# A change to a kernel

A Trainium2 kernel in Tile for eight cores. Each change is traced through the code before it is run; then its result is given, and at the end why.

## The inputs

From the reference program:

~~~python
kernel_name = 'mk_decoder_preln_d1_seqx_r4_af5845'
~~~

The reference program's inputs, by name, type and shape, before any split over the cores:

~~~text
x: bfloat16 [8, 112, 1024]
ctx_4096: bfloat16 [8, 375, 1024]
L0_attn_W_in: bfloat16 [4096, 1024]
L0_attn_conv_w: bfloat16 [2048, 4]
L0_attn_conv_b: bfloat16 [2048]
L0_attn_W_x: bfloat16 [96, 2048]
L0_attn_W_dt: bfloat16 [2048, 64]
L0_attn_b_dt: bfloat16 [2048]
L0_attn_A_log: bfloat16 [2048, 16]
L0_attn_D: bfloat16 [2048]
L0_attn_W_out: bfloat16 [1024, 2048]
L0_ffn_router_weight: bfloat16 [64, 1024]
L0_ffn_router_bias: bfloat16 [64]
L0_ffn_expert_bias: bfloat16 [64, 1024]
~~~

## The kernel

This version passes the check below.

~~~python
import concourse.bass as bass
import concourse.tile as tile
from concourse import mybir
from concourse.masks import make_identity
BF = mybir.dt.bfloat16
F32 = mybir.dt.float32
A = mybir.AluOpType
ACT = mybir.ActivationFunctionType
AX = mybir.AxisListType
ET = mybir.EngineType
RG = [list(range(8))]
ALL = ("core_a", "core_b", "hbm")
L = 112
H = 1024
N = 16
LK = 375
GR = [(0, 2), (2, 3), (5, 3)]
def input_shard_spec():
    return {
        "ctx_4096": (ALL, None, None),
        "L0_attn_conv_w": (ALL, None),
        "L0_attn_conv_b": (ALL,),
        "L0_attn_W_x": (None, ALL),
        "L0_attn_W_dt": (ALL, None),
        "L0_attn_b_dt": (ALL,),
        "L0_attn_A_log": (ALL, None),
        "L0_attn_D": (ALL,),
        "L0_attn_W_out": (None, ALL),
    }
def kernel(tc, ins, outs):
    nc = tc.nc
    with (
        tc.sbuf_pool(name="const", bufs=1) as cp,
        tc.sbuf_pool(name="work", bufs=2) as wp,
        tc.sbuf_pool(name="big", bufs=1) as bigp,
        tc.psum_pool(name="pm", bufs=2) as pm,
        tc.psum_pool(name="py", bufs=2) as py,
        tc.psum_pool(name="pb", bufs=2) as pb,
        tc.tile_pool(name="dram", bufs=1, space=bass.MemoryType.DRAM) as dp,
        tc.manual_schedule(engines={ET.Activation, ET.PE, ET.DVE, ET.Pool, ET.SP}),
    ):
        body(tc, nc, ins, outs[0], cp, wp, bigp, pm, py, pb, dp)
def body(tc, nc, ins, out, cp, wp, bigp, pm, py, pb, dp):
    x, ctx = ins["x"], ins["ctx_4096"]
    W_in, W_x, W_dt, W_out = (ins["L0_attn_" + k] for k in ("W_in", "W_x", "W_dt", "W_out"))
    V, P, T, SY = nc.vector, nc.gpsimd, nc.tensor, nc.sync
    S = nc.scalar
    pid = SY.partition_id()
    def mt(shape, dt, name):
        return pm.tile(shape, dt, tag="m", name=name)
    def bt(shape, dt, name):
        return pb.tile(shape, dt, tag="b", name=name)
    def yt(shape, dt, name):
        return py.tile(shape, dt, tag="y", name=name)
    def flat(ap):
        return ap.rearrange("p a b -> p (a b)")
    xl = [wp.tile([L, N * L], BF, tag="bd", name="xl%d" % b, bufs=6)[:, 0:H] for b in range(5)]
    for b in range(2):
        S.dma_start(out=xl[b], in_=x[b, :, :])
    S.preload_act_table_set("natural_log_exp_and_others")
    wraw = bigp.tile([128, 4, H], BF, name="wraw", offset=22528)
    for i, off in enumerate((0, 128)):
        SY.dma_start(out=wraw[:, i, :], in_=W_in[bass.ds(pid * 256 + off, 128), :])
    wx = cp.tile([96, 256], BF, name="wx")
    SY.dma_start(out=wx[:], in_=W_x[:, :])
    for b in range(2, 5):
        SY.dma_start(out=xl[b], in_=x[b, :, :])
    wdt = cp.tile([128, 2, 64], BF, name="wdt")
    SY.dma_start(out=wdt[:], in_=W_dt[:, :].rearrange("(c p) r -> p c r", p=128))
    xown = cp.tile([L, H], BF, name="xown")
    SY.dma_start(out=xown[:], in_=x[bass.ds(pid, 1), :, :].rearrange("b l h -> (b l) h"))
    hTa = wp.tile([128, 5, 8 * L], BF, tag="da", name="hTa", bufs=3)
    worw = wp.tile([128, 8, 256], BF, tag="da", name="worw", bufs=3)
    for i, off in enumerate((2048, 2176)):
        SY.dma_start(out=wraw[:, 2 + i, :], in_=W_in[bass.ds(pid * 256 + off, 128), :])
    SY.dma_start(out=worw[:], in_=W_out[:, :].rearrange("(c p) d -> p c d", p=128))
    ident = cp.tile([128, 128], BF, name="ident")
    make_identity(nc, ident[:])
    mhalf = cp.tile([128, 1], F32, name="mhalf")
    V.memset(mhalf[:], -0.5)
    ones = cp.tile([1, 336], BF, name="ones")
    V.memset(ones[:], 1.0)
    eps6 = cp.tile([128, 1], F32, name="eps6")
    V.memset(eps6[:], 1e-6)
    eps5 = cp.tile([128, 1], F32, name="eps5")
    V.memset(eps5[:], 1e-5)
    alog = cp.tile([128, 2, N], BF, name="alog")
    P.dma_start(out=alog[:], in_=ins["L0_attn_A_log"][:, :].rearrange("(c p) n -> p c n", p=128))
    cw = cp.tile([128, 2, 4], BF, name="cw")
    P.dma_start(out=cw[:], in_=ins["L0_attn_conv_w"][:, :].rearrange("(c p) k -> p c k", p=128))
    cb = cp.tile([128, 2], BF, name="cb")
    P.dma_start(out=cb[:], in_=ins["L0_attn_conv_b"][:].rearrange("(c p) -> p c", p=128))
    dvec = cp.tile([128, 2], BF, name="dvec")
    P.dma_start(out=dvec[:], in_=ins["L0_attn_D"][:].rearrange("(c p) -> p c", p=128))
    bdt = cp.tile([1, 256], BF, name="bdt")
    P.dma_start(out=bdt[:], in_=ins["L0_attn_b_dt"][:].unsqueeze(0))
    xpad = cp.tile([128, 2, 8, 115], BF, name="xpad")
    V.memset(xpad[:, :, :, 0:3], 0.0)
    G = cp.tile([96, 96], BF, name="G")
    cdiag = cp.tile([128, 2, 4, 128], BF, name="cdiag")
    ddiag = cp.tile([128, 2, 128], BF, name="ddiag")
    aneg = cp.tile([128, 2, N], F32, name="aneg")
    dvf = cp.tile([128, 2], F32, name="dvf")
    cbf = cp.tile([128, 2], F32, name="cbf")
    hT = bigp.tile([128, 8, 8 * L], BF, name="hT", offset=0)
    hTv = hT[:].rearrange("p b (k l) -> p b k l", k=8)
    winT = bigp.tile([128, 8, 512], BF, name="winT", offset=14336)
    wxT = cp.tile([128, 2, 96], BF, name="wxT")
    wdtT = cp.tile([64, 256], BF, name="wdtT")
    u = cp.tile([128, 2, 8, L], BF, name="u")
    sg = cp.tile([128, 2, 8, L], BF, name="sg")
    ysb = [cp.tile([128, 8, L], BF, name="ysb%d" % c) for c in range(2)]
    yall = [cp.tile([128, 8, L], BF, name="yall%d" % c) for c in range(2)]
    cscr = dp.tile([8, N, L], BF, name="cscr")
    bscr = [dp.tile([L, N * L], BF, name="bscr%d" % i) for i in range(3)]
    def win_part(c, eng):
        pt = bt([128, 8, 128], BF, "wtp%d" % c)
        for k in range(8):
            T.transpose(pt[:, k, :], wraw[:, c, k * 128 : (k + 1) * 128], ident[:])
        if eng is V:
            V.tensor_copy(winT[:, :, c * 128 : (c + 1) * 128], pt[:])
        else:
            S.copy(winT[:, :, c * 128 : (c + 1) * 128], pt[:])
    def stats(src, name):
        st = wp.tile([128, 2, 6], F32, tag="st", name=name)
        n = src.shape[0]
        for j in range(2):
            V.bn_stats(st[0:n, j, :], src[:, j * 512 : (j + 1) * 512])
        mv = wp.tile([128, 2], F32, tag="mv", name=name + "mv", bufs=3)
        V.bn_aggr(mv[0:n, :], st[0:n].rearrange("p a b -> p (a b)"))
        return mv
    def rstd_of(mv, name):
        ve = wp.tile([L, 1], F32, tag="ve", name=name + "e")
        V.tensor_scalar(ve[:], mv[0:L, 1:2], 1e-5, None, A.add)
        r = wp.tile([L, 1], F32, tag="rs", name=name, bufs=3)
        P.tensor_tensor(r[:], ve[:], mhalf[0:L, 0:1], A.pow)
        return r
    def h_transpose(h, pt):
        for k in range(8):
            T.transpose(pt[:, k, :], h[:, k * 128 : (k + 1) * 128], ident[0:L, 0:L])
    zz = cp.tile([128, 512], BF, name="zz")
    V.memset(zz[:], 0.0)
    def warm(n, cols):
        t = bt([128, 512], F32, "warm")
        for i in range(n):
            T.matmul(t[:, 0:cols], zz[:, 0:128], zz[:, 0:cols], start=True, stop=True)
    sv = {}
    def proj(ps, col, rhs, n):
        for k in range(8):
            T.matmul(ps, winT[:, k, col * 128 : (col + 1) * 128], rhs(k), start=(k == 0), stop=(k == 7))
    def rhs_of(gi):
        b0, nb = GR[gi]
        if gi < 2:
            return lambda k: hTav[:, b0 : b0 + nb, k, :]
        return lambda k: hTv[:, b0 : b0 + nb, k, :]
    def u_proj(gi, c, evac):
        u_mm(gi, c)
        u_ev(gi, c, evac)
    def u_mm(gi, c):
        b0, nb = GR[gi]
        ps = (mt if gi == 2 else yt)([128, nb, L], F32, "xp")
        proj(ps[:], c, rhs_of(gi), nb * L)
        sv["xp%d" % c] = ps
    def u_ev(gi, c, evac):
        b0, nb = GR[gi]
        ps = sv["xp%d" % c]
        dst = xpad[:, c, b0 : b0 + nb, 3:115]
        if evac is V:
            V.tensor_copy(dst, ps[:])
        else:
            S.copy(dst, ps[:])
    def u_conv(gi, c, fn):
        b0, nb = GR[gi]
        pc = mt([128, nb, L], F32, "cv")
        for j in range(4):
            T.matmul(pc[:], cdiag[:, c, j, :], xpad[:, c, b0 : b0 + nb, j : j + L], start=(j == 0), stop=(j == 3))
        if fn is None:
            sv["cv%d" % c] = pc
        else:
            S.activation(u[:, c, b0 : b0 + nb, :], pc[:], fn, bias=cbf[:, c : c + 1])
    ssm = [None, None, None]
    def head_x(gi, eng=None):
        b0, nb = GR[gi]
        px = mt([96, nb * L], F32, "ssmp")
        for c in range(2):
            T.matmul(px[:], wxT[:, c, :], flat(u[:, c, b0 : b0 + nb, :]), start=(c == 0), stop=(c == 1))
        sm = wp.tile([96, nb * L], BF, tag="smine", name="smine")
        (S.copy if eng is None else eng.tensor_copy)(sm[:], px[:])
        every = wp.tile([96, 8, nb * L], BF, tag="ssm", name="ssm%d" % gi)
        with tc.collective(replica_groups=RG, shared_outs=[every[:]], sems=1, stream="x%d" % (gi % 2)) as cc:
            (rs,) = cc.sems
            inc = cc.remote_dma_broadcast_einops(every[:], sm[:], remote_sem=rs, repeat="R p f -> S p R f")
            cc.wait_inc(rs, inc, acquire=[every[:]])
        ssm[gi] = every
    def rstd(mv, eng):
        r = wp.tile([L, 1], F32, tag="rs", name="lnr", bufs=3)
        if eng is S:
            S.activation(r[:], mv[0:L, 1:2], ACT.Ln, bias=eps5[0:L, :])
            S.activation(r[:], r[:], ACT.Exp, scale=-0.5)
            return r
        ve = wp.tile([L, 1], F32, tag="ve", name="lnre")
        V.tensor_scalar(ve[:], mv[0:L, 1:2], 1e-5, None, A.add)
        P.tensor_tensor(r[:], ve[:], mhalf[0:L, 0:1], A.pow)
        return r
    def normed(src, mv, r):
        h = wp.tile([L, H], BF, tag="h", name="h", bufs=3)
        V.tensor_scalar(h[:], src, mv[0:L, 0:1], r[:], A.subtract, A.mult)
        return h
    hTav = hTa[:].rearrange("p b (k l) -> p b k l", k=8)
    def h_tr(h, b, full):
        pt = mt([128, 8, L], BF, "hlp")
        h_transpose(h, pt)
        if full:
            S.copy(hTav[:, b, :, :], pt[:])
        else:
            S.copy(hTav[:, b, 0:4, :], pt[:, 0:4, :])
            V.tensor_copy(hTav[:, b, 4:8, :], pt[:, 4:8, :])
    P.memset(G[:], 0.0)
    P.memset(G[0:64, 0:64], 1.0 / 64.0)
    P.memset(G[0:96, 64:96], 1.0 / 16.0)
    for lo, base, cm in ((64, -64, 1), (64, 79, -1), (80, -80, 1)):
        P.affine_select(
            G[:, lo : lo + 16], G[:, lo : lo + 16], pattern=[[0, 16]], compare_op=A.is_ge, fill=0.0, base=base,
            channel_multiplier=cm,
        )
    P.tensor_copy(cbf[:], cb[:])
    cwf = cp.tile([128, 2, 4], F32, name="cwf")
    P.tensor_copy(cwf[:], cw[:])
    P.tensor_copy(dvf[:], dvec[:])
    def mk_cdiag(c):
        for j in range(4):
            V.tensor_scalar(cdiag[:, c, j, :], ident[:], cwf[:, c, j : j + 1], None, A.mult)
    bdiag = {}
    dt_ready = set()
    cbc = {}
    dts = [None] * 3
    dtuTs = [None] * 3
    def st0(gi):
        b0, nb = GR[gi]
        px = (bt if gi == 0 else mt)([96, nb * L], F32, "px")
        for r in range(8):
            T.matmul(px[:], ident[0:96, 0:96], ssm[gi][:, r, :], start=(r == 0), stop=(r == 7))
        sq = wp.tile([96, nb * L], BF, tag="sq", name="sq")
        S.activation(sq[:], px[:], ACT.Square)
        sv["px"], sv["sq"] = px, sq
    def st1p(gi):
        b0, nb = GR[gi]
        pv = (bt if gi == 0 else mt)([96, nb * L], F32, "pvar")
        T.matmul(pv[:], G[:], sv["sq"][:], start=True, stop=True)
        sv["pv"] = pv
    def st1a(gi):
        b0, nb = GR[gi]
        pv = sv["pv"]
        rs = wp.tile([96, nb * L], F32, tag="rms", name="rms", bufs=1)
        S.activation(rs[:], pv[:], ACT.Ln, bias=eps6[0:96, :])
        S.activation(rs[:], rs[:], ACT.Exp, scale=-0.5)
        sv["rs"] = rs
    def st1b(gi):
        b0, nb = GR[gi]
        rs = sv["rs"]
        nT = wp.tile([96, 3, L], BF, tag="nT", name="nT")
        V.tensor_tensor(flat(nT[:, 0:nb, :]), sv["px"][:], rs[:], A.mult)
        sv["nT"] = nT
        dts[gi] = wp.tile([128, 2, 3, L], F32, tag="dt", name="dt%d" % gi)
        dtuTs[gi] = wp.tile([L, 2, 3, 128], BF, tag="dtuT", name="dtuT%d" % gi)
    def st2(gi):
        b0, nb = GR[gi]
        nT = sv["nT"]
        SY.dma_start(out=cscr[b0 : b0 + nb, :, :].rearrange("b n l -> n b l"), in_=nT[80:96, 0:nb, :])
        if gi > 0:
            for bb in range(nb):
                full = bscr[bb][:, :]
                d = bass.AP(full.tensor, full.offset, [[L, N], [N * L + 1, L], [1, 1]])
                with nc.allow_non_contiguous_dma("diag"):
                    SY.dma_start(out=d, in_=nT[64:80, bb, :].unsqueeze(2))
        for bb in range(nb):
            b = b0 + bb
            cbt = wp.tile([128, N * L], BF, tag="cbc", name="cbc%d" % b, bufs=6)
            sv["spl"] = SY.dma_start(out=cbt[:], in_=cscr[b, :, :].rearrange("n l -> (n l)").partition_broadcast(128)).ins
            cbc[b] = cbt
            bd = wp.tile([L, N * L], BF, tag="bd", name="bd%d" % b, bufs=6)
            if gi > 0:
                SY.dma_start(out=bd[:], in_=bscr[bb][:, :])
            bdiag[b] = bd
    def b_local():
        pt = yt([L, 2, 96], BF, "btok")
        for bb in range(2):
            T.transpose(pt[:, bb, :], sv["nT"][:, bb, :], ident[0:96, 0:96])
        bt1 = wp.tile([L, 2, N], BF, tag="bt1", name="bt1", bufs=1)
        S.copy(bt1[:], pt[:, :, 64:80])
        for bb in range(2):
            P.affine_select(
                bdiag[bb][:].rearrange("p (n l) -> p n l", n=N), bt1[:, bb, :].unsqueeze(2).broadcast_to([L, N, L]),
                pattern=[[0, N], [-1, L]], compare_op=A.is_equal, fill=0.0, base=0, channel_multiplier=1,
            )
    def st3(gi, c, tag=None):
        b0, nb = GR[gi]
        pd = (tag or mt)([128, nb * L], F32, "dtp")
        T.matmul(pd[:], wdtT[:, c * 128 : (c + 1) * 128], flat(sv["nT"][0:64, 0:nb, :]), start=True, stop=False)
        T.matmul(pd[:], bdt[0:1, c * 128 : (c + 1) * 128], ones[0:1, 0 : nb * L], start=False, stop=True)
        sv["pd%d" % c] = pd
    def st3a(gi, c):
        nb = GR[gi][1]
        e = wp.tile([128, nb * L], F32, tag="spe", name="spe")
        S.activation(e[:], sv["pd%d" % c][:], ACT.Exp)
        S.activation(e[:], e[:], ACT.Ln, bias=1.0)
        sv["e%d" % c] = e
    def st4(gi, c):
        b0, nb = GR[gi]
        dv = flat(dts[gi][:, c, 0:nb, :])
        V.scalar_tensor_tensor(dv, sv["pd%d" % c][:], 30.0, sv["e%d" % c][:], A.max, A.min)
        du = wp.tile([128, 3, L], BF, tag="du", name="du")
        V.tensor_tensor(flat(du[:, 0:nb, :]), dv, flat(u[:, c, b0 : b0 + nb, :]), A.mult)
        sv["du%d" % c] = du
        dt_ready.add((gi, c))
    def st5(gi, c, eng=None):
        b0, nb = GR[gi]
        pu = (mt if gi else yt)([L, nb, 128], BF, "dup")
        for bb in range(nb):
            T.transpose(pu[:, bb, :], sv["du%d" % c][:, bb, :], ident[:])
        (S.copy if eng is None else eng.tensor_copy)(dtuTs[gi][:, c, 0:nb, :], pu[:])
    gp = {}
    def gate_half(c, q, hh):
        if hh == 0:
            gp[(c, q)] = mt([128, 4, L], F32, "gp")
        ps = gp[(c, q)]
        for k in range(4 * hh, 4 * hh + 4):
            T.matmul(
                ps[:], winT[:, k, (2 + c) * 128 : (3 + c) * 128], hTv[:, 4 * q : 4 * q + 4, k, :],
                start=(k == 0), stop=(k == 7),
            )
    def silu_win(aps):
        S.preload_act_table_set("silu_and_others")
        if aps is None:
            for c in range(2):
                S.activation(u[:, c, 5:8, :], sv["cv%d" % c][:], ACT.Silu, bias=cbf[:, c : c + 1])
        for ap in aps or []:
            v = ap.rearrange("p c b l -> p c (b l)")
            S.activation(v, v, ACT.Silu)
        S.preload_act_table_set("natural_log_exp_and_others")
    def win_part_late(c):
        pt = mt([128, 8, 128], BF, "wtp%d" % c)
        for k in range(8):
            T.transpose(pt[:, k, :], wraw[:, c, k * 128 : (k + 1) * 128], ident[:])
        V.tensor_copy(winT[:, :, c * 128 : (c + 1) * 128], pt[:])
    def late_gate(c):
        yo = flat(ysb[c][:, 0:5, :])
        V.tensor_tensor(yo, yo, flat(sg[:, c, 0:5, :]), A.mult)
    womine = cp.tile([128, 2, H], BF, name="womine")
    def wout_tr(c):
        pt = mt([128, 8, 128], BF, "wop")
        for k in range(8):
            T.transpose(pt[:, k, :], worw[:, k, c * 128 : (c + 1) * 128], ident[:])
        V.tensor_copy(womine[:, c, :], flat(pt[:]))
    woT = bigp.tile([128, 8, 2 * H], BF, name="woT", offset=0)
    def wout_send():
        with tc.collective(replica_groups=RG, shared_outs=[woT[:]], sems=1, stream="h") as cc:
            (rs,) = cc.sems
            inc = cc.remote_dma_broadcast_einops(
                woT[:], womine[:].rearrange("p c h -> p (c h)"), remote_sem=rs, repeat="R p f -> S p R f",
            )
            cc.wait_inc(rs, inc, acquire=[woT[:]])
    cx = cp.tile([128, 3, H], BF, name="cx")
    rw = cp.tile([64, H], BF, name="rw")
    eb = cp.tile([64, H], BF, name="eb")
    rbb = cp.tile([L, 64], BF, name="rbb")
    ctxT = cp.tile([128, 8, LK], BF, name="ctxT")
    rwT = cp.tile([128, 8, 64], BF, name="rwT")
    KC = (128, 128, 119)
    def ctx_load():
        SY.dma_start(out=cx[:, 0:2, :], in_=ctx[0, 0:256, :].rearrange("(c p) h -> p c h", p=128))
        SY.dma_start(out=cx[0:119, 2, :], in_=ctx[0, 256:375, :])
        SY.dma_start(out=rw[:], in_=ins["L0_ffn_router_weight"][:, :])
        SY.dma_start(out=eb[:], in_=ins["L0_ffn_expert_bias"][:, :])
        SY.dma_start(out=rbb[:], in_=ins["L0_ffn_router_bias"][:].partition_broadcast(L))
    nones = cp.tile([128, 128], BF, name="nones")
    cen = {}
    def center_mm(t, n, name):
        pc = mt([128, n], F32, name)
        for k in range(8):
            T.matmul(pc[:], nones[:], t[:, k, :], start=(k == 0), stop=(k == 7))
        cen[name] = [t, n, pc]
    def center_ev(name):
        t, n, pc = cen[name]
        cm = cp.tile([128, n], BF, name=name + "m")
        S.copy(cm[:], pc[:])
        cen[name].append(cm)
    def center_fin(name):
        t, n, pc, cm = cen[name]
        V.tensor_tensor(t[:], t[:], cm[:].unsqueeze(1).broadcast_to([128, 8, n]), A.add)
    cxp = {}
    def ctx_mm(k):
        cxp[k] = mt([128, 2, 384], BF, "cxp")
        for i in range(2):
            for r, n in enumerate(KC):
                T.transpose(
                    cxp[k][:, i, r * 128 : r * 128 + n], cx[0:n, r, (k + i) * 128 : (k + i + 1) * 128], ident[0:n, 0:n]
                )
    def ctx_ev(k):
        S.copy(ctxT[:, k : k + 2, :], cxp[k][:, :, 0:LK])
    def rw_mm():
        cxp["rw"] = mt([128, 8, 64], BF, "rwp")
        for k in range(8):
            T.transpose(cxp["rw"][:, k, :], rw[:, k * 128 : (k + 1) * 128], ident[0:64, 0:64])
    def rw_ev():
        S.copy(rwT[:], cxp["rw"][:])
    zt = wp.tile([L, N * L], BF, tag="bd", name="zt", bufs=6)
    V.memset(zt[:], 0.0)
    V.memset(nones[:], -1.0 / 1024.0)
    def ev_h(b, pt, eng):
        (S.copy if eng is S else V.tensor_copy)(hTav[:, b, :, :], pt[:])
    def tr_h(h, b):
        pt = mt([128, 8, L], BF, "hlp")
        h_transpose(h, pt)
        return pt
    warm(12, 512)
    mv0 = stats(xl[0], "ln0")
    r0 = rstd(mv0, S)
    S.activation(aneg[:], alog[:], ACT.Exp)
    mv1 = stats(xl[1], "ln1")
    r1_ = rstd(mv1, S)
    h0 = normed(xl[0], mv0, r0)
    win_part(0, S)
    h1 = normed(xl[1], mv1, r1_)
    pt0 = tr_h(h0, 0)
    ev_h(0, pt0, S)
    pt1 = tr_h(h1, 1)
    mk_cdiag(0)
    ev_h(1, pt1, V)
    win_part(1, S)
    mv2 = stats(xl[2], "ln2")
    r2 = rstd(mv2, P)
    S.preload_act_table_set("silu_and_others")
    u_mm(0, 0)
    pt = bt([128, 2, 96], BF, "wxp")
    for c in range(2):
        T.transpose(pt[:, c, :], wx[:, c * 128 : (c + 1) * 128], ident[0:96, 0:96])
    u_ev(0, 0, S)
    S.copy(wxT[:], pt[:])
    mv3_ = stats(xl[3], "ln3")
    r3_ = rstd(mv3_, P)
    u_mm(0, 1)
    u_ev(0, 1, S)
    h2 = normed(xl[2], mv2, r2)
    u_conv(0, 0, ACT.Silu)
    mk_cdiag(1)
    u_conv(0, 1, ACT.Silu)
    pt2 = tr_h(h2, 2)
    mv4 = stats(xl[4], "ln4")
    r4 = rstd(mv4, P)
    head_x(0)
    ev_h(2, pt2, S)
    h3 = normed(xl[3], mv3_, r3_)
    pt3 = tr_h(h3, 3)
    ev_h(3, pt3, S)
    h4 = normed(xl[4], mv4, r4)
    pt4 = tr_h(h4, 4)
    warm(4, 256)
    ev_h(4, pt4, V)
    mvo = stats(xown[:], "lno")
    ro = rstd(mvo, P)
    u_mm(1, 0)
    u_ev(1, 0, S)
    u_mm(1, 1)
    u_ev(1, 1, S)
    st0(0)
    ho = normed(xown[:], mvo, ro)
    V.tensor_scalar(aneg[:], aneg[:], -1.0, None, A.mult)
    u_conv(1, 0, ACT.Silu)
    st1p(0)
    u_conv(1, 1, ACT.Silu)
    S.preload_act_table_set("natural_log_exp_and_others")
    pt = mt([128, 8, L], BF, "hop")
    h_transpose(ho, pt)
    mine = wp.tile([128, 8 * L], BF, tag="mm", name="hmine", bufs=3)
    V.tensor_copy(mine[:], flat(pt[:]))
    st1a(0)
    head_x(1, V)
    pt = mt([64, 2, 128], BF, "wdp")
    for c in range(2):
        T.transpose(pt[:, c, :], wdt[:, c, :], ident[:])
    V.tensor_copy(wdtT[:], pt[:].rearrange("p c d -> p (c d)"))
    for c in range(2):
        V.tensor_scalar(ddiag[:, c, :], ident[:], dvf[:, c : c + 1], None, A.mult)
    win_part_late(2)
    st1b(0)
    st2(0)
    st3(0, 0)
    st3a(0, 0)
    b_local()
    win_part_late(3)
    st4(0, 0)
    st5(0, 0, V)
    st3(0, 1)
    wout_tr(0)
    wout_tr(1)
    with tc.collective(replica_groups=RG, shared_outs=[hT[:]], sems=1, stream="h") as cc:
        (rs_,) = cc.sems
        inc = cc.remote_dma_broadcast_einops(hT[:], mine[:], remote_sem=rs_, repeat="R p f -> S p R f")
        cc.wait_inc(rs_, inc, acquire=[hT[:]])
    for i in range(3):
        SY.dma_start(out=bscr[i][:, :], in_=zt[:])
    U = [(gi, c, hf) for gi in range(3) for c in range(2) for hf in range(2)]
    SL = [(j, bb) for j, (gi, c, hf) in enumerate(U) for bb in range(GR[gi][1])]
    das = {}
    dbs = {}
    mms = {}
    yps = {}
    def exp1(j, i):
        gi, c, hf = U[j]
        nb = GR[gi][1]
        if i == 0:
            das[j] = wp.tile([128, 3, 8, L], F32, tag="da", name="da%d" % j, bufs=3)
            P.memset(das[j][:, 0:nb, :, 0:1], 0.0)
        n = hf * 8 + i
        S.activation(
            das[j][:, 0:nb, i, 1:L], dts[gi][:, c, 0:nb, 1:L], ACT.Exp, scale=aneg[:, c, n : n + 1]
        )
    def dbu(s):
        j, bb = SL[s]
        gi, c, hf = U[j]
        b = GR[gi][0] + bb
        db = bt([128, 1024], F32, "dbu")
        o = hf * 896
        lt = dtuTs[gi][:, c, bb, :]
        T.matmul(db[:, 0:512], lt, bdiag[b][:, o : o + 512], start=True, stop=True)
        T.matmul(db[:, 512:896], lt, bdiag[b][:, o + 512 : o + 896], start=True, stop=True)
        dbs[s] = db
    def scan(s):
        j, bb = SL[s]
        t = wp.tile([128, 8, L], BF, tag="s", name="s", bufs=3)
        V.tensor_tensor_scan(flat(t[:]), flat(das[j][:, bb, :, :]), dbs.pop(s)[:, 0:896], 0.0, A.mult, A.add)
        return t
    def mult(s, t, eng):
        j, bb = SL[s]
        gi, c, hf = U[j]
        b = GR[gi][0] + bb
        m = wp.tile([128, 8, L], BF, tag="mm", name="mm", bufs=3)
        eng.tensor_tensor(flat(m[:]), flat(t[:]), cbc[b][:, hf * 896 : hf * 896 + 896], A.mult)
        mms[s] = m
    def nsum(s):
        j, bb = SL[s]
        gi, c, hf = U[j]
        b0, nb = GR[gi]
        if (gi, c) not in yps:
            yps[(gi, c)] = yt([128, 3, L], F32, "yp")
            T.matmul(
                flat(yps[(gi, c)][:, 0:nb, :]), ddiag[:, c, :], flat(u[:, c, b0 : b0 + nb, :]), start=True, stop=False
            )
        yp = yps[(gi, c)]
        m = mms.pop(s)
        last = hf == 1 and bb == nb - 1
        for n in range(8):
            T.matmul(yp[:, bb, :], ident[:], m[:, n, :], start=False, stop=(last and n == 7))
        return (gi, c) if last else None
    def gating(gi, c):
        b0, nb = GR[gi]
        yo = flat(ysb[c][:, b0 : b0 + nb, :])
        yp = flat(yps[(gi, c)][:, 0:nb, :])
        if gi < 2:
            V.tensor_copy(yo, yp)
        else:
            V.tensor_tensor(yo, yp, flat(sg[:, c, b0 : b0 + nb, :]), A.mult)
    def send_y(c):
        with tc.collective(replica_groups=RG, shared_outs=[yall[c][:]], sems=1, stream="x%d" % c) as cc:
            (rs,) = cc.sems
            inc = cc.remote_dma_broadcast_einops(yall[c][:], ysb[c][:], remote_sem=rs, rearrange="R p S f -> S p R f")
            cc.wait_inc(rs, inc, acquire=[yall[c][:]])
    EQ = [(j, i) for j in range(12) for i in range(8)]
    ep = [0]
    def emit_exps(n, maxj):
        for _ in range(n):
            if ep[0] >= len(EQ):
                return
            j, i = EQ[ep[0]]
            if j > maxj or U[j][0:2] not in dt_ready:
                return
            exp1(j, i)
            ep[0] += 1
    emit_exps(8, 0)
    dbu(0)
    st3a(0, 1)
    emit_exps(4, 1)
    x1p = []
    def wout_c0(hh):
        t = mt([L, 512], F32, "x1p%d" % hh)
        x1p.append(t)
        T.matmul(t[:], ident[0:L, 0:L], xown[:, hh * 512 : hh * 512 + 512], start=True, stop=False)
        for r in range(8):
            T.matmul(t[:], yall[0][:, r, :], woT[:, r, hh * 512 : hh * 512 + 512], start=False, stop=False)
    gev = lambda c, q: S.copy(sg[:, c, 4 * q : 4 * q + 4, :], gp[(c, q)][:])
    bg = {
        0: [lambda: st0(1), lambda: st4(0, 1)],
        1: [lambda: st5(0, 1), lambda: st1p(1), lambda: st1a(1)],
        2: [lambda: st1b(1), lambda: st2(1)],
        3: [lambda: st3(1, 0), lambda: st3a(1, 0)],
        4: [lambda: st4(1, 0), lambda: st3(1, 1)],
        5: [lambda: st5(1, 0), lambda: st3a(1, 1), lambda: u_mm(2, 0)],
        6: [lambda: st4(1, 1), lambda: u_ev(2, 0, S), ctx_load],
        7: [lambda: st5(1, 1), lambda: u_mm(2, 1)],
        8: [lambda: u_ev(2, 1, S), lambda: u_conv(2, 0, None)],
        9: [lambda: u_conv(2, 1, None)],
        10: [lambda: silu_win(None), lambda: gate_half(0, 0, 0)],
        11: [lambda: head_x(2), lambda: gate_half(0, 0, 1)],
        12: [lambda: gev(0, 0)],
        13: [lambda: st0(2)],
        14: [lambda: st1p(2), lambda: st1a(2)],
        15: [lambda: st1b(2), lambda: st2(2), lambda: st3(2, 0), lambda: st3a(2, 0)],
        16: [lambda: st4(2, 0), lambda: st3(2, 1)],
        17: [lambda: st5(2, 0), lambda: st3a(2, 1), lambda: gate_half(1, 0, 0)],
        18: [lambda: st4(2, 1), lambda: gate_half(1, 0, 1)],
        19: [lambda: st5(2, 1), lambda: gev(1, 0), lambda: gate_half(0, 1, 0)],
        20: [lambda: gate_half(0, 1, 1)],
        21: [lambda: gev(0, 1), lambda: gate_half(1, 1, 0)],
        22: [lambda: gate_half(1, 1, 1), wout_send],
        23: [lambda: gev(1, 1), lambda: silu_win([sg[:]])],
        24: [lambda: ctx_mm(0)],
        25: [lambda: ctx_ev(0), lambda: ctx_mm(2)],
        26: [lambda: ctx_ev(2), lambda: ctx_mm(4), lambda: late_gate(0)],
        27: [lambda: ctx_ev(4), lambda: ctx_mm(6)],
        28: [lambda: ctx_ev(6), rw_mm, lambda: late_gate(1)],
        29: [rw_ev, lambda: center_mm(ctxT, LK, "cxm")],
        30: [lambda: center_ev("cxm"), lambda: center_mm(rwT, 64, "rwm")],
        31: [lambda: center_ev("rwm"), lambda: wout_c0(0)],
    }
    pend = []
    ready_gate = []
    NS = len(SL)
    for s in range(NS):
        j = SL[s][0]
        gi = U[j][0]
        t = scan(s)
        mult(s, t, V if s == NS - 1 else P)
        if s + 1 < NS:
            dbu(s + 1)
        for g in ready_gate:
            gating(*g)
            if g == (2, 0):
                send_y(0)
        ready_gate = []
        if s >= 2:
            g = nsum(s - 2)
            if g:
                ready_gate.append(g)
        emit_exps(4 if gi == 0 else 3, j + 2)
        for f in bg.get(s, []):
            f()
        if s == NS - 1:
            pass
    for s in (NS - 2, NS - 1):
        g = nsum(s)
        if g:
            ready_gate.append(g)
    for g in ready_gate:
        gating(*g)
    send_y(1)
    wout_c0(1)
    center_fin("cxm")
    center_fin("rwm")
    for hh in range(2):
        for r in range(8):
            T.matmul(
                x1p[hh][:], yall[1][:, r, :], woT[:, r, H + hh * 512 : H + hh * 512 + 512], start=False, stop=(r == 7)
            )
    def psum_T(name):
        q = wp.tile([L, H], BF, tag="h", name=name, bufs=3)
        st = wp.tile([128, 2, 6], F32, tag="st", name=name + "st")
        S.copy(q[:, 0:512], x1p[0][:])
        V.bn_stats(st[0:L, 0, :], x1p[0][:])
        V.tensor_copy(q[:, 512:1024], x1p[1][:])
        qT = wp.tile([128, 8, L], BF, tag="mm", name=name + "T", bufs=3)
        pt = bt([128, 8, L], BF, name + "p")
        for k in range(8):
            T.transpose(pt[:, k, :], q[:, k * 128 : (k + 1) * 128], ident[0:L, 0:L])
        S.copy(qT[:, 0:4, :], pt[:, 0:4, :])
        V.bn_stats(st[0:L, 1, :], x1p[1][:])
        V.tensor_copy(qT[:, 4:8, :], pt[:, 4:8, :])
        mv = wp.tile([128, 2], F32, tag="mv", name=name + "mv", bufs=3)
        V.bn_aggr(mv[0:L, :], st[0:L].rearrange("p a b -> p (a b)"))
        return qT, mv, rstd_of(mv, name + "r")
    qT, mv1, r1 = psum_T("q")
    pq = bt([L, LK], F32, "qk")
    for k in range(8):
        T.matmul(pq[:], qT[:, k, :], ctxT[:, k, :], start=(k == 0), stop=(k == 7))
    nmx = cp.tile([L, 1], F32, name="nmx")
    V.reduce_max(nmx[:], pq[:], axis=AX.X)
    V.tensor_scalar(nmx[:], nmx[:], r1[:], -1.0, A.mult, A.mult)
    ex = cp.tile([L, 384], BF, name="ex")
    esum = cp.tile([L, 1], F32, name="esum")
    S.activation(ex[:, 0:LK], pq[:], ACT.Exp, bias=nmx[:], scale=r1[:], accum_out=esum[:])
    einv = cp.tile([L, 1], F32, name="einv")
    V.reciprocal(einv[:], esum[:])
    V.tensor_scalar(ex[:, 0:LK], ex[:, 0:LK], einv[:], None, A.mult)
    pe = bt([128, 3, L], BF, "exp")
    for r, n in enumerate(KC):
        T.transpose(pe[0:n, r, :], ex[:, r * 128 : r * 128 + n], ident[0:L, 0:L])
    eT = cp.tile([128, 3, L], BF, name="eT")
    S.copy(eT[:, 0:2, :], pe[:, 0:2, :])
    V.tensor_copy(eT[0:119, 2, :], pe[0:119, 2, :])
    for hh in range(2):
        for r, n in enumerate(KC):
            T.matmul(
                x1p[hh][:], eT[0:n, r, :], cx[0:n, r, hh * 512 : hh * 512 + 512], start=False, stop=(r == 2),
                skip_group_check=True,
            )
    fT, mv3, r3 = psum_T("f")
    pl = yt([L, 64], F32, "lg")
    for k in range(8):
        T.matmul(pl[:], fT[:, k, :], rwT[:, k, :], start=(k == 0), stop=(k == 7))
    lg = cp.tile([L, 64], F32, name="lgs")
    V.scalar_tensor_tensor(lg[:], pl[:], r3[:], rbb[:], A.mult, A.add)
    m8 = cp.tile([L, 8], F32, name="m8")
    V.max(m8[:], lg[:])
    nm = cp.tile([L, 1], F32, name="nm")
    V.tensor_scalar(nm[:], m8[:, 0:1], -1.0, None, A.mult)
    el = cp.tile([L, 64], F32, name="el")
    lsum = cp.tile([L, 1], F32, name="lsum")
    S.activation(el[:], lg[:], ACT.Exp, bias=nm[:], accum_out=lsum[:])
    lrep = cp.tile([L, 64], F32, name="lrep")
    V.match_replace(lrep[:], m8[:], lg[:], -1e30)
    wd = cp.tile([L, 64], F32, name="wd")
    ws = cp.tile([L, 1], F32, name="ws")
    V.scalar_tensor_tensor(wd[:], lrep[:], -1e29, el[:], A.is_le, A.mult, accum_out=ws[:])
    linv = cp.tile([L, 1], F32, name="linv")
    V.reciprocal(linv[:], lsum[:])
    wn = cp.tile([L, 64], BF, name="wn")
    V.tensor_scalar(wn[:], wd[:], linv[:], None, A.mult)
    pw = yt([64, L], BF, "wTp")
    T.transpose(pw[:], wn[:], ident[0:L, 0:L])
    wT = cp.tile([64, L], BF, name="wT")
    S.copy(wT[:], pw[:])
    s1 = cp.tile([L, 1], F32, name="s1")
    s2 = cp.tile([L, 1], F32, name="s2")
    V.tensor_scalar(s1[:], ws[:], linv[:], r3[:], A.mult, A.mult)
    V.tensor_scalar(s2[:], s1[:], mv3[0:L, 0:1], -1.0, A.mult, A.mult)
    V.tensor_scalar(s1[:], s1[:], 1.0, None, A.add)
    po = bt([L, H], F32, "bm")
    x2 = wp.tile([L, 2, 512], F32, tag="da", name="x2", bufs=3)
    S.activation(x2[:, 1, :], x1p[1][:], ACT.Identity, bias=s2[:], scale=s1[:])
    for hh in range(2):
        T.matmul(po[:, hh * 512 : hh * 512 + 512], wT[:], eb[:, hh * 512 : hh * 512 + 512], start=True, stop=True)
    V.tensor_scalar(x2[:, 0, :], x1p[0][:], s1[:], s2[:], A.mult, A.add)
    for hh in range(2):
        ob = wp.tile([L, 512], BF, tag="ob", name="ob%d" % hh)
        V.tensor_tensor(ob[:], x2[:, hh, :], po[:, hh * 512 : hh * 512 + 512], A.add)
        og = bigp.tile([L, 8, 512], BF, name="og%d" % hh, offset=8192 * hh)
        with tc.collective(replica_groups=RG, shared_outs=[og[:]], sems=1, stream="x%d" % hh) as cc:
            (rs,) = cc.sems
            inc = cc.remote_dma_broadcast_einops(og[:], ob[:], remote_sem=rs, repeat="R p f -> S p R f")
            cc.wait_inc(rs, inc, acquire=[og[:]])
        SY.dma_start(out=out[:, :, hh * 512 : hh * 512 + 512].rearrange("b l h -> l b h"), in_=og[:])
~~~

## The check

Each version is built for the chip and then run in the instruction-level simulator with its race detector on. The run must end, and the outputs must be finite and agree with the reference within bounds. A version can fail by a data race, a semaphore race, a deadlock, NaN or inf, wrong values, a read of memory that it has not written, or a refusal by the build. The simulator fills memory that was never written with NaN and refuses most reads of bytes that still belong to an earlier tile. Tile gives a tile its slot at its first write; tiles of one tag take their slots in the order in which the code first writes them, while other ready work may be reordered; a deadlock over slots is found when the kernel is built.

## Change 1, to the kernel above

~~~diff
--- before.py
+++ after.py
@@ -331,10 +331,12 @@
             )
     def silu_win(aps):
         S.preload_act_table_set("silu_and_others")
-        if aps is None:
+        if isinstance(aps, int):
+            b0, nb = GR[aps]
             for c in range(2):
-                S.activation(u[:, c, 5:8, :], sv["cv%d" % c][:], ACT.Silu, bias=cbf[:, c : c + 1])
-        for ap in aps or []:
+                S.activation(u[:, c, b0 : b0 + nb, :], sv["cv%d" % c][:], ACT.Silu, bias=cbf[:, c : c + 1])
+            aps = []
+        for ap in aps:
             v = ap.rearrange("p c b l -> p c (b l)")
             S.activation(v, v, ACT.Silu)
         S.preload_act_table_set("natural_log_exp_and_others")
@@ -348,10 +350,12 @@
         V.tensor_tensor(yo, yo, flat(sg[:, c, 0:5, :]), A.mult)
     womine = cp.tile([128, 2, H], BF, name="womine")
     def wout_tr(c):
-        pt = mt([128, 8, 128], BF, "wop")
+        pt = yt([128, 8, 128], BF, "wop")
         for k in range(8):
             T.transpose(pt[:, k, :], worw[:, k, c * 128 : (c + 1) * 128], ident[:])
-        V.tensor_copy(womine[:, c, :], flat(pt[:]))
+        sv["wop"] = pt
+    def wout_ev(c):
+        V.tensor_copy(womine[:, c, :], flat(sv["wop"][:]))
     woT = bigp.tile([128, 8, 2 * H], BF, name="woT", offset=0)
     def wout_send():
         with tc.collective(replica_groups=RG, shared_outs=[woT[:]], sems=1, stream="h") as cc:
@@ -427,6 +431,7 @@
     pt1 = tr_h(h1, 1)
     mk_cdiag(0)
     ev_h(1, pt1, V)
+    mk_cdiag(1)
     win_part(1, S)
     mv2 = stats(xl[2], "ln2")
     r2 = rstd(mv2, P)
@@ -443,57 +448,49 @@
     u_ev(0, 1, S)
     h2 = normed(xl[2], mv2, r2)
     u_conv(0, 0, ACT.Silu)
-    mk_cdiag(1)
     u_conv(0, 1, ACT.Silu)
     pt2 = tr_h(h2, 2)
     mv4 = stats(xl[4], "ln4")
     r4 = rstd(mv4, P)
     head_x(0)
+    S.preload_act_table_set("natural_log_exp_and_others")
     ev_h(2, pt2, S)
     h3 = normed(xl[3], mv3_, r3_)
     pt3 = tr_h(h3, 3)
     ev_h(3, pt3, S)
     h4 = normed(xl[4], mv4, r4)
     pt4 = tr_h(h4, 4)
+    pt = mt([64, 2, 128], BF, "wdp")
+    for c in range(2):
+        T.transpose(pt[:, c, :], wdt[:, c, :], ident[:])
     warm(4, 256)
     ev_h(4, pt4, V)
+    V.tensor_copy(wdtT[:], pt[:].rearrange("p c d -> p (c d)"))
+    V.tensor_scalar(aneg[:], aneg[:], -1.0, None, A.mult)
     mvo = stats(xown[:], "lno")
     ro = rstd(mvo, P)
+    st0(0)
+    st1p(0)
+    st1a(0)
     u_mm(1, 0)
-    u_ev(1, 0, S)
+    st1b(0)
+    st2(0)
+    u_ev(1, 0, V)
+    st3(0, 0, yt)
+    b_local()
+    st3a(0, 0)
+    ho = normed(xown[:], mvo, ro)
+    st4(0, 0)
+    st5(0, 0, V)
+    st3(0, 1)
     u_mm(1, 1)
-    u_ev(1, 1, S)
-    st0(0)
-    ho = normed(xown[:], mvo, ro)
-    V.tensor_scalar(aneg[:], aneg[:], -1.0, None, A.mult)
-    u_conv(1, 0, ACT.Silu)
-    st1p(0)
-    u_conv(1, 1, ACT.Silu)
-    S.preload_act_table_set("natural_log_exp_and_others")
-    pt = mt([128, 8, L], BF, "hop")
+    pt = bt([128, 8, L], BF, "hop")
     h_transpose(ho, pt)
     mine = wp.tile([128, 8 * L], BF, tag="mm", name="hmine", bufs=3)
     V.tensor_copy(mine[:], flat(pt[:]))
-    st1a(0)
-    head_x(1, V)
-    pt = mt([64, 2, 128], BF, "wdp")
-    for c in range(2):
-        T.transpose(pt[:, c, :], wdt[:, c, :], ident[:])
-    V.tensor_copy(wdtT[:], pt[:].rearrange("p c d -> p (c d)"))
+    u_ev(1, 1, V)
     for c in range(2):
         V.tensor_scalar(ddiag[:, c, :], ident[:], dvf[:, c : c + 1], None, A.mult)
-    win_part_late(2)
-    st1b(0)
-    st2(0)
-    st3(0, 0)
-    st3a(0, 0)
-    b_local()
-    win_part_late(3)
-    st4(0, 0)
-    st5(0, 0, V)
-    st3(0, 1)
-    wout_tr(0)
-    wout_tr(1)
     with tc.collective(replica_groups=RG, shared_outs=[hT[:]], sems=1, stream="h") as cc:
         (rs_,) = cc.sems
         inc = cc.remote_dma_broadcast_einops(hT[:], mine[:], remote_sem=rs_, repeat="R p f -> S p R f")
@@ -580,7 +577,10 @@
     emit_exps(8, 0)
     dbu(0)
     st3a(0, 1)
-    emit_exps(4, 1)
+    wout_tr(0)
+    win_part_late(2)
+    emit_exps(8, 1)
+    E = lambda n: (lambda: emit_exps(n, 11))
     x1p = []
     def wout_c0(hh):
         t = mt([L, 512], F32, "x1p%d" % hh)
@@ -590,19 +590,19 @@
             T.matmul(t[:], yall[0][:, r, :], woT[:, r, hh * 512 : hh * 512 + 512], start=False, stop=False)
     gev = lambda c, q: S.copy(sg[:, c, 4 * q : 4 * q + 4, :], gp[(c, q)][:])
     bg = {
-        0: [lambda: st0(1), lambda: st4(0, 1)],
-        1: [lambda: st5(0, 1), lambda: st1p(1), lambda: st1a(1)],
-        2: [lambda: st1b(1), lambda: st2(1)],
-        3: [lambda: st3(1, 0), lambda: st3a(1, 0)],
-        4: [lambda: st4(1, 0), lambda: st3(1, 1)],
-        5: [lambda: st5(1, 0), lambda: st3a(1, 1), lambda: u_mm(2, 0)],
-        6: [lambda: st4(1, 1), lambda: u_ev(2, 0, S), ctx_load],
-        7: [lambda: st5(1, 1), lambda: u_mm(2, 1)],
-        8: [lambda: u_ev(2, 1, S), lambda: u_conv(2, 0, None)],
-        9: [lambda: u_conv(2, 1, None)],
-        10: [lambda: silu_win(None), lambda: gate_half(0, 0, 0)],
-        11: [lambda: head_x(2), lambda: gate_half(0, 0, 1)],
-        12: [lambda: gev(0, 0)],
+        0: [lambda: st4(0, 1), lambda: wout_ev(0), lambda: wout_tr(1), lambda: u_conv(1, 0, None)],
+        1: [lambda: wout_ev(1), lambda: st5(0, 1, V), lambda: u_conv(1, 1, None)],
+        2: [lambda: silu_win(1), E(4), lambda: u_mm(2, 0)],
+        3: [lambda: head_x(1), E(4), lambda: u_ev(2, 0, V), lambda: win_part_late(3)],
+        4: [E(3), lambda: st0(1), E(3), lambda: st1p(1), lambda: st1a(1)],
+        5: [lambda: st1b(1), lambda: st2(1), lambda: st3(1, 0), E(2), lambda: st3a(1, 0)],
+        6: [lambda: st4(1, 0), E(4), lambda: st3(1, 1), lambda: st3a(1, 1)],
+        7: [lambda: st5(1, 0), E(4), lambda: u_mm(2, 1), ctx_load],
+        8: [lambda: st4(1, 1), lambda: u_ev(2, 1, S), E(3)],
+        9: [lambda: st5(1, 1), E(3), lambda: u_conv(2, 0, None), lambda: u_conv(2, 1, None)],
+        10: [E(3), lambda: silu_win(2), lambda: gate_half(0, 0, 0)],
+        11: [E(3), lambda: head_x(2), lambda: gate_half(0, 0, 1)],
+        12: [E(3), lambda: gev(0, 0)],
         13: [lambda: st0(2)],
         14: [lambda: st1p(2), lambda: st1a(2)],
         15: [lambda: st1b(2), lambda: st2(2), lambda: st3(2, 0), lambda: st3a(2, 0)],
@@ -642,7 +642,8 @@
             g = nsum(s - 2)
             if g:
                 ready_gate.append(g)
-        emit_exps(4 if gi == 0 else 3, j + 2)
+        if s >= 13:
+            emit_exps(3, j + 2)
         for f in bg.get(s, []):
             f()
         if s == NS - 1:
~~~

### Trace

1. Hunks in the diff's order.
- `silu_win(aps)`: an int selects a group through `GR[aps]`; reads `sv["cv0"]`, `sv["cv1"]`, writes `u[:, c, b0:b0+nb]`.
- `wout_tr`: its PSUM tile moves from tag "m" to tag "y"; the evacuation is split out as `wout_ev`, with the tile held in `sv["wop"]`.
- `mk_cdiag(1)` moves earlier; `preload_act_table_set("natural_log_exp_and_others")` moves up to just after `head_x(0)`.
- Before the loop: `wdp`, the `aneg` negation, `st0(0)` to `st5(0,0)` and `st3(0,1)` move up. `st3(0,0,yt)` uses tag "y" and `hop` uses tag "b". `u_ev(1,*)` moves to VectorE. `u_conv(1,*)`, `head_x(1)`, `win_part_late(2)` and `(3)`, and `wout_tr` leave this part.
- Just before the loop: `wout_tr(0)`, `win_part_late(2)`, `emit_exps(8, 1)`, and the helper `E`.
- `bg[0]` to `bg[12]` are rewritten: the group-1 chain runs later.
- The loop's `emit_exps` runs only for `s >= 13`.

2. Tag "y" (2 slots) before the loop. The order of first writes is xp(0,0), xp(0,1), xp(1,0), dtp(0,0), btok, dup(0,0), xp(1,1), wop0. btok takes the slot of xp(1,0), freed by `u_ev(1, 0, V)`, which stands earlier. dup(0,0) takes that of btok, freed by the copy into `bt1`, which stands earlier. xp(1,1) takes that of dtp(0,0), read by `st3a(0, 0)` and `st4(0, 0)`, both earlier. wop0 needs dup(0,0), freed by `st5(0, 0, V)`. All closed.

3. Tag "b" before the loop, from `warm(4, 256)` on: warm, px, pvar, hop, dbu0, dbu1. hop takes the slot of pvar, read by `st1a(0)`, earlier. dbu0 takes that of px, last read by `st1b(0)`. dbu1 needs hop, read by the copy into `mine`. No wait points forward.

4. Activation tables: does any function run under the wrong set? The two group-0 Silu calls come before the moved preload. `st0(0)` (Square) and `st1a(0)` (Ln, Exp) follow it. `silu_win(1)` loads the silu set, runs both calls and loads natural_log_exp again before `E(4)`. Square already runs under that set in `st0(1)` of the old code. Nothing wrong found here.

5. Exponentials against scans. `U` has j0 to j3 for group 0 and j4 to j7 for group 1. `SL` gives two trips to each of j0 to j3 (s 0 to 7) and three to each later j, so s = 8 is j4. Counts: 16 before the loop; bg2 20; bg3 24 (j2 is scanned from s=4 and needs 24); bg4 30; bg5 32 (j3 from s=6 needs 32). In bg6 `st4(1,0)` precedes `E(4)`, giving 36; bg7 gives 40 (j4 from s=8 needs 40). bg8 43, bg9 46, bg10 49 (j5 from s=11 needs 48); bg11 52, bg12 55; s=13 58 (j6 from s=14 needs 56). s=15 reaches 64 (j7 from s=17 needs 64). At s=16 `dt_ready` lacks (2,0), so none is emitted; s=17 67, s=19 73 (j8 at s=20 needs 72). s=27 reaches 96. Every scan has its exponentials.

6. Tag "da" (3 slots): worw, hTa, das0, das1, das2 and so on. das2 is first written in bg2 and needs worw free; `wout_tr(0)` is before the loop and `wout_tr(1)` in bg0. das3 (bg4) needs das0, scanned at s=0 and 1. das4 (bg6) needs das1, scanned at s=2 and 3. Closed.

7. Tag "y" in the loop: wop1 (bg0) takes xp(1,1)'s slot, evacuated before the loop. dup(0,1) (bg1) takes wop0's, freed by `wout_ev(0)` in bg0. yp(0,0) at s=2 takes wop1's, freed by `wout_ev(1)` in bg1. yp(0,1) at s=6 needs dup(0,1), copied by VectorE in bg1. `sv["wop"]` is read by `wout_ev(0)` before `wout_tr(1)` replaces it.

8. Tag "m" in the loop. cv(1,0) in bg0 takes the slot of wtp2, evacuated before the loop. cv(1,1) in bg1 needs dtp(0,1), read last by `st4(0,1)` in bg0. xp(2,0) in bg2 follows `silu_win(1)`. wtp3 in bg3 follows `u_ev(2, 0, V)`. In bg7 dup(1,0) needs dtp(1,0), read by `st4(1,0)` in bg6.
xp(2,1) in bg7 needs dup(1,0) or dtp(1,1) free, and the last reader of dtp(1,1), `st4(1, 1)`, is only in bg8. Is that a cycle? VectorE reaches it after scan(8), and scan(8) waits for `dbu(8)`, issued on TensorE at s=7 before the bg7 calls. The slot wait by itself therefore closes no cycle.

9. That step rests on `dbu(8)`, so its operands must exist. `dbu` reads `lt = dtuTs[gi][:, c, bb, :]`. `SL[8]` is (4, 0) and `U[4]` is (1, 0, 0), so it reads `dtuTs[1][:, 0, 0, :]`. Who writes those bytes? Only `st5(1, 0)`, by `(S.copy ...)(dtuTs[gi][:, c, 0:nb, :], pu[:])`.

10. When does each run? The loop body is scan, mult, `if s + 1 < NS: dbu(s + 1)`, gating, nsum, exps, and then `for f in bg.get(s, [])`. At s=7 it issues `dbu(8)` and only afterwards runs `bg[7]`, whose first entry is `st5(1, 0)`. The old table had `st5(1, 0)` in bg[5], two trips ahead. The tile object exists, since `st1b(1)` in bg5 runs `dtuTs[gi] = wp.tile(...)`, so no Python error hides the case. No byte of it has been written when the read is coded.

11. Can reordering save it? `manual_schedule` names the engines PE, Activation, DVE, Pool and SP. A read placed before the write has no earlier writer of that tile to depend on; the later copy becomes a write after the read. The tile has had no first write, so it has no slot with valid data either.

12. Other reads of this kind: dbu(0) follows `st5(0, 0, V)`; dbu(4) at s=3 follows `st5(0, 1, V)` in bg1; dbu(14) at s=13 follows bg9; dbu(20) at s=19 follows bg17; dbu(26) at s=25 follows bg19. Only group 1, c = 0, is late. `bdiag[2]` is loaded by `st2(1)` in bg5, in time.

13. Remaining places: `st3(1,1)` uses group 1's `nT` before `st1b(2)` replaces `sv["nT"]`. `silu_win(1)` reads its `cv` tiles before `u_conv(2,*)` replaces them. `wout_send` in bg22 follows `wout_ev`. No second fault.

14. Forecast: the slot and exponential counts hold, but `dbu(8)` takes `dtuTs[1]` as its stationary operand before `st5(1, 0)` has written it. This is certain on every schedule. It should show as a read of never-written memory, ahead of any NaN that reaches an output.

Verdict before the run: it reads memory that it has not written, or goes out of bounds (chance of passing: 3 in 100).

### Result

The version read memory that it had not written, or went out of bounds.

~~~text
concourse.bass_interp.WorkerFailure: Worker process crashed during simulation: 1 (exit code 1), 2 (exit code 1), 3 (exit code 1), 4 (exit code 1), 5 (exit code 1), 6 (exit code 1), 7 (exit code 1), 8 (exit code 1)
Worker 1 raised RuntimeError: Attempt to read data for sbuf tensor dtuT1_739 (id: 123) accessed memory that's uninitialized
(The other workers' errors are in this exception's `raised`, and on stderr.)
~~~

## Trying a fix

Steps 9 and 10 found it: `dtuT1_739` in the message is `dtuTs[1]`, read by `dbu(8)` at s=7 before `st5(1, 0)` opens `bg[7]`. A repair must put that copy ahead of `dbu(8)`, after `st4(1, 0)`; the end of `bg[6]` does.

~~~diff
--- before.py
+++ after.py
@@ -597,6 +597,6 @@
         4: [E(3), lambda: st0(1), E(3), lambda: st1p(1), lambda: st1a(1)],
         5: [lambda: st1b(1), lambda: st2(1), lambda: st3(1, 0), E(2), lambda: st3a(1, 0)],
-        6: [lambda: st4(1, 0), E(4), lambda: st3(1, 1), lambda: st3a(1, 1)],
-        7: [lambda: st5(1, 0), E(4), lambda: u_mm(2, 1), ctx_load],
+        6: [lambda: st4(1, 0), E(4), lambda: st3(1, 1), lambda: st3a(1, 1), lambda: st5(1, 0)],
+        7: [E(4), lambda: u_mm(2, 1), ctx_load],
         8: [lambda: st4(1, 1), lambda: u_ev(2, 1, S), E(3)],
         9: [lambda: st5(1, 1), E(3), lambda: u_conv(2, 0, None), lambda: u_conv(2, 1, None)],
~~~

The copy into `dtuTs[1]` for c = 0 now precedes `dbu(8)`. Tag "m" keeps its order dtp(1,0), dtp(1,1), dup(1,0), xp(2,1), and dup(1,0) needs only dtp(1,0), released by `st4(1, 0)` earlier in the same trip. Exponential counts stay 36 after s=6 and 40 after s=7. `dbu(14)` still follows `st5(1, 1)`. The remaining risk is a second fault in the reordered collectives or their slots, hidden by the early stop. Chance of passing: 82 in 100.

The patched version passed the check.

The run confirms that with `st5(1, 0)` at the end of `bg[6]` the version passes in the simulator; the patched version was not run on a chip. The patch cures the fault: the copy is coded ahead of `dbu(8)`. It gives up the place of `st5(1, 0)` behind `dbu(8)`, nothing else of the change. Directly after `st4(1, 0)` in `bg[6]` the code shows another place, untested.

## Why change 1 failed

The rule is Tile's: a tile's write must be coded before its read, since Tile derives a read's dependency from earlier writers only. Within a trip `dbu(s + 1)` is coded before the entries of `bg[s]`. What protected these lines before the change was `st5(1, 0)` in `bg[5]`, two trips before `dbu(8)`. A chip would be harmed as well (not run): the stationary operand would be whatever bytes lay there.

The trace in hindsight. Step 10 decided it, with step 9 supplying the operand. Step 3 lists dbu1 among the tiles before the loop, though `dbu(1)` is issued in trip 0; the slot order it gives still holds. Recounted: the exponential totals of step 5 (40 after trip 7, 49 after trip 10, 58 after trip 13, 73 after trip 19, 96 after trip 27) agree with the code, as do the slot order of step 7 and the late-write list of step 12. Step 11 inferred how the builder treats a read coded before the first write; the message settles that the build completed and the simulator refused the read. The pass of the patched version, which leaves the other reordered lines in place, supports steps 2, 3 and 5 to 8 in the build and the simulator only. The trace named no second fault, and the run showed none.

To carry over. When stages are moved between slots of a software-pipelined table, compare each moved write with the prefetching reader in the loop body: an entry in `bg[s]` comes after `dbu(s + 1)` of the same trip, so a writer of an operand of that `dbu` placed there is one trip too late, while a writer that only `scan(s + 1)` needs, such as the exponentials, is still in time there.
